# A change to a kernel

A Trainium2 kernel in raw Bass for eight cores. Each change is traced through the code before it is run; then its result is given, and at the end why.

## The inputs

From the reference program:

~~~python
kernel_name = 'mk_rec_standalone_d1_rec_r8_d2cd60'
_drawn_inputs = setup_inputs
def setup_inputs(seed: int=0):
    np.random.seed(seed)
    _w = jnp.asarray
    def _rec_inputs():
        import jax
        import jax.numpy as jnp
        _rk = jax.random.key(seed)
        r_inputs = -7.10856e-05 + 0.999911 * jax.random.normal(jax.random.fold_in(_rk, 1), (2048, 128, 128), jnp.float32)
        return r_inputs
    r_inputs = _rec_inputs()
    def _L0_rec_setup():
        import jax, jax.numpy as jnp
        import numpy as np
        BS, F, E = (512, 128, 128)
        A, NH = (128, 2)
        key = jax.random.key(seed)
        ks = jax.random.split(key, 12)
        s = 0.02
        return {'inputs': jax.random.normal(ks[0], (BS, F, E), dtype=jnp.float32), 'unary_w': jax.random.normal(ks[1], (NH, E), dtype=jnp.float32) * s, 'unary_b': jax.random.normal(ks[2], (NH,), dtype=jnp.float32) * s, 'wq_w': jax.random.normal(ks[3], (A, E), dtype=jnp.float32) * s, 'wq_b': jax.random.normal(ks[4], (A,), dtype=jnp.float32) * s, 'wk_w': jax.random.normal(ks[5], (A, E), dtype=jnp.float32) * s, 'wk_b': jax.random.normal(ks[6], (A,), dtype=jnp.float32) * s, 'wv_w': jax.random.normal(ks[7], (A, E), dtype=jnp.float32) * s, 'wv_b': jax.random.normal(ks[8], (A,), dtype=jnp.float32) * s, 'res_w': jax.random.normal(ks[9], (E, E), dtype=jnp.float32) * s, 'res_b': jax.random.normal(ks[10], (E,), dtype=jnp.float32) * s}
    _L0_rec_all = _L0_rec_setup()
    _L0_rec_in = {k: v for k, v in _L0_rec_all.items() if k in ('unary_w', 'unary_b', 'wq_w', 'wq_b', 'wk_w', 'wk_b', 'wv_w', 'wv_b', 'res_w', 'res_b')}
    del _L0_rec_all
    return {'r_inputs': r_inputs, 'L0_rec_unary_w': _L0_rec_in['unary_w'], 'L0_rec_unary_b': _L0_rec_in['unary_b'], 'L0_rec_wq_w': _L0_rec_in['wq_w'], 'L0_rec_wq_b': _L0_rec_in['wq_b'], 'L0_rec_wk_w': _L0_rec_in['wk_w'], 'L0_rec_wk_b': _L0_rec_in['wk_b'], 'L0_rec_wv_w': _L0_rec_in['wv_w'], 'L0_rec_wv_b': _L0_rec_in['wv_b'], 'L0_rec_res_w': _L0_rec_in['res_w'], 'L0_rec_res_b': _L0_rec_in['res_b']}
def setup_inputs(seed=0):
    import zlib
    import numpy as np
    out = dict(_drawn_inputs(seed))
    spreads = {}
    factors = {'L0_rec_unary_b': 200.0,
     'L0_rec_wq_w': 8.0,
     'L0_rec_wq_b': 8.0,
     'L0_rec_wk_w': 8.0,
     'L0_rec_wk_b': 8.0}
    for name, (base, spread) in spreads.items():
        noise = np.random.default_rng([zlib.crc32(name.encode()), seed]).standard_normal(out[name].shape)
        drawn = base * np.exp(spread * noise) if base else spread * noise
        out[name] = jnp.asarray(drawn.astype(out[name].dtype))
    for name, factor in factors.items():
        out[name] = (out[name] * factor).astype(out[name].dtype)
    return out
~~~

## The kernel

This version passes the check below.

~~~python
from contextlib import ExitStack
import concourse.bass as bass
from concourse import mybir
F32 = mybir.dt.float32
F32R = mybir.dt.float32r
ALU = mybir.AluOpType
ACT = mybir.ActivationFunctionType
AX = mybir.AxisListType
CORES = 8
GROUP = 4
SPAN = 8
QUERY, KEY = 0, 1
def attention_kernel(nc, x, w_qk, w_vru, b_qk, b_vru, out):
    GROUPS, E, _, F = x.shape
    A = w_qk.shape[2]
    VRU = w_vru.shape[1]
    VR = 2 * A
    NH = VRU - VR
    DPH = A // NH
    FH = F // NH
    N = NH * FH
    SPAN_BS = SPAN * GROUP
    INV_SQRT = float(DPH) ** -0.5
    assert NH == 2 and F == E == A == N == 128 and GROUPS % SPAN == 0
    assert INV_SQRT == 0.125
    def exists(t):
        return 0 <= t < GROUPS
    def wait(eng, sem, value):
        if value > 0:
            eng.wait_ge(sem, value)
    with ExitStack() as ctx:
        def sb(name, shape, dtype=F32):
            return ctx.enter_context(nc.sbuf_tensor(name, shape, dtype))
        BANK = 512
        def bank(name, banks=1):
            return ctx.enter_context(nc.psum_tensor(name, [128, banks * BANK], F32))
        def sem(name):
            return ctx.enter_context(nc.semaphore(name))
        X_RING, SPLIT_RING, VR_RING, QK_RING, V_RING, ATTN_RING, ROW_RING, OUT_RING = 6, SPAN + 3, SPAN + 6, 4, 4, 4, 4, 3
        ident = sb("ident", [128, 128])
        wqk = sb("wqk", [E, 2, A])
        wqk_hi = sb("wqk_hi", [E, 2, A], F32R)
        wqk_lo = sb("wqk_lo", [E, 2, A], F32R)
        wvru = sb("wvru", [E, VRU])
        wvru_hi = sb("wvru_hi", [E, VRU], F32R)
        wvru_lo = sb("wvru_lo", [E, VRU], F32R)
        w_mean = sb("w_mean", [E, 2, NH, DPH])
        bqk = sb("bqk", [A, NH, 2])
        b_centred = sb("b_centred", [A, 2])
        ones = sb("ones", [1, F])
        b_row = sb("b_row", [1, VRU])
        bvru = sb("bvru", [F, VRU])
        x_in = sb("x_in", [E, X_RING, GROUP, F])
        x_hi = sb("x_hi", [E, SPLIT_RING, GROUP, F], F32R)
        x_lo = sb("x_lo", [E, SPLIT_RING, GROUP, F], F32R)
        xsum = sb("xsum", [E, 2, NH, SPAN_BS])
        offset = sb("offset", [A, 2, 2, NH, SPAN_BS])
        vr = sb("vr", [F, VR_RING, 2 * NH, GROUP, DPH])
        v = sb("v", [N, V_RING, NH, GROUP, DPH])
        qk = sb("qk", [128, QK_RING, 2, GROUP, NH + 1, FH])
        neg_max = sb("neg_max", [N, 2, NH, GROUP])
        row_sum = sb("row_sum", [N, ROW_RING, NH, GROUP])
        row_inv = sb("row_inv", [N, ROW_RING, NH, GROUP])
        attn = sb("attn", [N, ATTN_RING, NH, GROUP, N])
        attn_t = sb("attn_t", [N, 2, GROUP, NH, N])
        o_sb = sb("o_sb", [F, OUT_RING, GROUP, A])
        u_logit = sb("u_logit", [F, 2, SPAN_BS, NH])
        u_neg_max = sb("u_neg_max", [SPAN_BS, NH])
        u_exp = sb("u_exp", [SPAN_BS, NH, F])
        u_sum = sb("u_sum", [SPAN_BS, NH])
        u_inv = sb("u_inv", [SPAN_BS, NH])
        u_soft = sb("u_soft", [SPAN_BS, NH, NH, FH])
        unary = sb("unary", [N, 2, NH, SPAN_BS])
        vru_banks = bank("vru_banks", 2)
        qk_bank = bank("qk_bank")
        s_banks = bank("s_banks", NH)
        t_banks = bank("t_banks", 2)
        o_bank = bank("o_bank")
        x_loaded = [sem(f"x_loaded{r}") for r in range(X_RING)]
        qk_crossed = [sem(f"qk_crossed{r}") for r in range(QK_RING)]
        v_crossed = [sem(f"v_crossed{r}") for r in range(V_RING // 2)]
        out_stored = [sem(f"out_stored{r}") for r in range(OUT_RING)]
        wvru_loaded, b_row_loaded = sem("wvru_loaded"), sem("b_row_loaded")
        wqk_loaded, bqk_loaded = sem("wqk_loaded"), sem("bqk_loaded")
        ones_ready, b_spread, bvru_ready = sem("ones_ready"), sem("b_spread"), sem("bvru_ready")
        wq_scaled, wqk_hi_ready = sem("wq_scaled"), sem("wqk_hi_ready")
        ident_zeroed, ident_ready = sem("ident_zeroed"), sem("ident_ready")
        constant_step = sem("constant_step")
        wvru_hi_ready, wvru_lo_ready, constants_ready = sem("wvru_hi_ready"), sem("wvru_lo_ready"), sem("constants_ready")
        hi_ready, lo_ready = sem("hi_ready"), sem("lo_ready")
        xsum_ready, xsum_share_ready = sem("xsum_ready"), sem("xsum_share_ready")
        mean_ready, offset_ready = sem("mean_ready"), sem("offset_ready")
        vru_ready, vru_copied = sem("vru_ready"), sem("vru_copied")
        qk_ready, qk_copied = sem("qk_ready"), sem("qk_copied")
        s_ready = sem("s_ready")
        max_ready, exp_done = sem("max_ready"), sem("exp_done")
        inv_ready = sem("inv_ready")
        attn_ready, attn_share_ready = sem("attn_ready"), sem("attn_share_ready")
        attn_t_ready, attn_t_copied = sem("attn_t_ready"), sem("attn_t_copied")
        attn_t_share_copied = sem("attn_t_share_copied")
        o_ready, o_copied = sem("o_ready"), sem("o_copied")
        u_turned, u_max_ready = sem("u_turned"), sem("u_max_ready")
        u_exp_done = sem("u_exp_done")
        u_inv_ready, u_soft_ready = sem("u_inv_ready"), sem("u_soft_ready")
        unary_turned, unary_copied = sem("unary_turned"), sem("unary_copied")
        first_bank = t_banks[:, 0:BANK]
        logits_turned = first_bank[0:SPAN_BS, 0:NH * F].rearrange("p (h n) -> p h n", h=NH)
        means = first_bank[:, 0:2 * NH * SPAN_BS].rearrange("p (w n) -> p w n", w=2)
        weights_turned = first_bank[:, 0:NH * SPAN_BS].rearrange("p (g b) -> p g b", g=NH)
        DMA = 16
        CONSTANTS = 5
        WARM, WARM_ON = 11, 2
        SHARED = 2
        FIRST = -SPAN - 1
        def span(t):
            return t // SPAN + 1
        def lanes(t):
            return slice(t % SPAN * GROUP, (t % SPAN + 1) * GROUP)
        def half(i):
            return slice(i * 64, (i + 1) * 64)
        def value_banks(u, pair):
            return s_banks if u < SPAN and pair == 1 else vru_banks
        def score_banks(c):
            return vru_banks if late(c) and c % 2 == 1 else s_banks
        def shared(c):
            return c >= GROUPS - SHARED
        def on_scalar(u):
            return u in (3, 5, 7, 9, 10, 11)
        def scalar_sums(u):
            return sum(on_scalar(w) for w in range(u + 1))
        def copied_by_vector(d, pair):
            return d in (GROUPS - 4, GROUPS - 3) or (d, pair) == (GROUPS - 1, 1)
        def wait_copied(eng, d, pair):
            if exists(d):
                so_far = [copied_by_vector(i // 2, i % 2) for i in range(2 * d + pair + 1)]
                if copied_by_vector(d, pair):
                    eng.wait_ge(attn_t_share_copied, sum(so_far))
                else:
                    eng.wait_ge(attn_t_copied, len(so_far) - sum(so_far))
        def late(c):
            return c + 2 >= GROUPS - SPAN
        block = ctx.enter_context(nc.Block())
        @block.sync
        def _(sp):
            def load(t):
                sp.dma_start(x_in[:, t % X_RING, :, :], x[t]).then_inc(x_loaded[t % X_RING], DMA)
            def token_values(t):
                sp.wait_ge(vru_copied, 2 * t + 4)
                wait(sp, o_ready, t - V_RING + 2)
                to, of = t % V_RING, t % VR_RING
                for g in range(NH):
                    for h in range(NH):
                        sp.dma_start(v[half(h), to:to + 2, g, :, :],
                                     vr[half(g), of:of + 2, h, :, :]).then_inc(v_crossed[to // 2], DMA)
            sp.dma_start(wvru[:, :], w_vru).then_inc(wvru_loaded, DMA)
            load(0)
            sp.dma_start(b_row[:, :], b_vru.unsqueeze(0)).then_inc(b_row_loaded, DMA)
            load(1)
            sp.dma_start(wqk[:, :, :], w_qk).then_inc(wqk_loaded, DMA)
            load(2)
            sp.dma_start(bqk[:, :, :], b_qk).then_inc(bqk_loaded, DMA)
            for t in range(3, X_RING):
                load(t)
            for s in range(FIRST, GROUPS + 5):
                e, ahead = s - 5, s + SPAN + X_RING
                if exists(s - 3) and s % 2 == 1:
                    token_values(s - 3)
                if exists(e):
                    sp.wait_ge(o_copied, e + 1)
                    sp.dma_start(out[e], o_sb[:, e % OUT_RING, :, :]).then_inc(out_stored[e % OUT_RING], DMA)
                if exists(s):
                    sp.wait_ge(qk_copied, 2 * s + 2)
                    sp.dma_start(qk[half(0), s % QK_RING, :, :, 1, :],
                                 qk[half(1), s % QK_RING, :, :, 0, :]).then_inc(qk_crossed[s % QK_RING], DMA)
                    sp.dma_start(qk[half(1), s % QK_RING, :, :, 1, :],
                                 qk[half(0), s % QK_RING, :, :, 2, :]).then_inc(qk_crossed[s % QK_RING], DMA)
                if ahead >= X_RING and exists(ahead):
                    sp.wait_ge(lo_ready, ahead - X_RING + 1)
                    wait(sp, xsum_ready, ahead - X_RING + 1 - scalar_sums(ahead - X_RING))
                    wait(sp, xsum_share_ready, scalar_sums(ahead - X_RING))
                    load(ahead)
            for r in range(OUT_RING):
                sp.wait_ge(out_stored[r], DMA * ((GROUPS - 1 - r) // OUT_RING + 1))
        @block.gpsimd
        def _(pool):
            nc.gpsimd.memset(ones[:, :], 1.0).then_inc(ones_ready, 1)
            nc.gpsimd.memset(ident[:, :], 0.0).then_inc(ident_zeroed, 1)
            pool.wait_ge(ident_zeroed, 1)
            nc.gpsimd.affine_select(out=ident[:, :], in_=ident[:, :], compare_op=ALU.not_equal, fill=1.0,
                                    base=0, pattern=[[-1, 128]], channel_multiplier=1).then_inc(ident_ready, 1)
            def low_part(a):
                pool.wait_ge(hi_ready, a + 1)
                nc.gpsimd.tensor_tensor(x_lo[:, a % SPLIT_RING, :, :], x_in[:, a % X_RING, :, :],
                                        x_hi[:, a % SPLIT_RING, :, :].bitcast(F32), ALU.subtract).then_inc(lo_ready, 1)
            def weights(c):
                if c % SPAN == 0:
                    pool.wait_ge(unary_copied, span(c))
                for g in range(NH - shared(c)):
                    pool.wait_ge(inv_ready, 2 * c + g + 1)
                    for b in range(GROUP):
                        at = c % SPAN * GROUP + b
                        last = nc.gpsimd.tensor_scalar(
                            attn[:, c % ATTN_RING, g, b, :], attn[:, c % ATTN_RING, g, b, :],
                            row_inv[:, c % ROW_RING, g, b:b + 1], unary[:, c // SPAN % 2, g, at:at + 1], ALU.mult, ALU.add)
                    last.then_inc(attn_ready, 1)
            def constants():
                pool.wait_ge(wqk_hi_ready, 1)
                for r in range(NH):
                    nc.gpsimd.tensor_tensor(w_mean[:, :, r, :], wqk[:, :, 0:DPH], wqk[:, :, DPH:A], ALU.add).then_inc(constants_ready, 1)
                nc.gpsimd.tensor_tensor(wqk_lo[:, :, :], wqk[:, :, :], wqk_hi[:, :, :].bitcast(F32), ALU.subtract).then_inc(constants_ready, 1)
                pool.wait_ge(bqk_loaded, DMA)
                nc.gpsimd.tensor_tensor(b_centred[:, :], bqk[:, 0, :], bqk[:, 1, :], ALU.subtract).then_inc(constant_step, 1)
                pool.wait_ge(constant_step, 1)
                nc.gpsimd.tensor_scalar(b_centred[:, QUERY:KEY], b_centred[:, QUERY:KEY], INV_SQRT / NH, None,
                                        ALU.mult).then_inc(constants_ready, 1)
                nc.gpsimd.tensor_scalar(b_centred[:, KEY:], b_centred[:, KEY:], 1.0 / NH, None, ALU.mult).then_inc(constants_ready, 1)
            for s in range(FIRST, GROUPS + 3):
                if exists(s + SPAN + 1):
                    low_part(s + SPAN + 1)
                if s == FIRST + 3:
                    constants()
                if exists(s - 3):
                    weights(s - 3)
        @block.scalar
        def _(act):
            def high_part(a):
                wait(act, qk_ready, 2 * (a - SPLIT_RING) + 2)
                act.wait_ge(x_loaded[a % X_RING], DMA * (a // X_RING + 1))
                nc.scalar.copy(x_hi[:, a % SPLIT_RING, :, :], x_in[:, a % X_RING, :, :]).then_inc(hi_ready, 1)
            def sums(u):
                for b in range(GROUP):
                    for g in range(NH):
                        at = u % SPAN * GROUP + b
                        if u < SPAN:
                            unused = attn[:, u // 2, g, b, 0:FH]
                        else:
                            unused = attn_t[:, (u - SPAN) // 2 % 2, b, g, half(u % 2)]
                        last = nc.scalar.activation(unused,
                                                    x_in[:, u % X_RING, b, g * FH:(g + 1) * FH], ACT.Copy,
                                                    accum_out=xsum[:, u // SPAN % 2, g, at:at + 1])
                last.then_inc(xsum_share_ready, 1)
            def attn_t_copy(d, pair):
                act.wait_ge(attn_t_ready, 2 * d + pair + 1)
                nc.scalar.copy(attn_t[:, d % 2, 2 * pair:2 * pair + 2, :, :].rearrange("p b g n -> p (b g n)"),
                               t_banks[:, pair * BANK:(pair + 1) * BANK]).then_inc(attn_t_copied, 1)
            def exponentials(c, g):
                act.wait_ge(max_ready, 2 * c + g + 1)
                for b in range(GROUP):
                    last = nc.scalar.activation(
                        attn[:, c % ATTN_RING, g, b, :], score_banks(c)[:, g * BANK + b * N:g * BANK + (b + 1) * N], ACT.Exp,
                        bias=neg_max[:, c % 2, g, b:b + 1], scale=1.0, accum_out=row_sum[:, c % ROW_RING, g, b:b + 1])
                last.then_inc(exp_done, 1)
            for s in range(FIRST, GROUPS):
                a, c, t = s + SPAN + 1, s - 3, s - 4
                if exists(a):
                    high_part(a)
                    if on_scalar(a):
                        sums(a)
                if s == FIRST + 2:
                    act.wait_ge(wqk_loaded, DMA)
                    nc.scalar.mul(wqk[:, QUERY, :], wqk[:, QUERY, :], INV_SQRT).then_inc(wq_scaled, 1)
                    act.wait_ge(wq_scaled, 1)
                    nc.scalar.copy(wqk_hi[:, :, :], wqk[:, :, :]).then_inc(wqk_hi_ready, 1)
                if s % SPAN == 1 and exists(s):
                    act.wait_ge(u_max_ready, span(s))
                    for h in range(NH):
                        nc.scalar.activation(u_exp[:, h, :], logits_turned[:, h, :], ACT.Exp,
                                             bias=u_neg_max[:, h:h + 1], scale=1.0,
                                             accum_out=u_sum[:, h:h + 1]).then_inc(u_exp_done, 1)
                if exists(c):
                    exponentials(c, 0)
                    exponentials(c, 1)
                if exists(t):
                    attn_t_copy(t, 0)
                    attn_t_copy(t, 1)
            for c in (GROUPS - 3, GROUPS - 2, GROUPS - 1):
                exponentials(c, 0)
                exponentials(c, 1)
            attn_t_copy(GROUPS - 2, 0)
            attn_t_copy(GROUPS - 2, 1)
            attn_t_copy(GROUPS - 1, 0)
        @block.vector
        def _(dve):
            dve.wait_ge(wvru_loaded, DMA)
            nc.vector.tensor_copy(wvru_hi[:, :], wvru[:, :]).then_inc(wvru_hi_ready, 1)
            dve.wait_ge(wvru_hi_ready, 1)
            nc.vector.tensor_tensor(wvru_lo[:, :], wvru[:, :], wvru_hi[:, :].bitcast(F32), ALU.subtract).then_inc(wvru_lo_ready, 1)
            dve.wait_ge(b_spread, 1)
            nc.vector.tensor_copy(bvru[:, :], qk_bank[:, 0:VRU]).then_inc(bvru_ready, 1)
            dve.wait_ge(bvru_ready, 1)
            def centre(s, which):
                dve.wait_ge(qk_ready, 2 * s + which + 1)
                nc.vector.tensor_tensor(
                    qk[:, s % QK_RING, which, :, 0:NH + 1:2, :].rearrange("p b g f -> p g b f"),
                    qk_bank[:, :].rearrange("p (b g f) -> p g b f", b=GROUP, g=NH),
                    offset[:, s // SPAN % 2, which, :, lanes(s)].unsqueeze(3).broadcast_to([A, NH, GROUP, FH]),
                    ALU.add).then_inc(qk_copied, 1)
            def sums(u):
                dve.wait_ge(x_loaded[u % X_RING], DMA * (u // X_RING + 1))
                nc.vector.tensor_reduce(xsum[:, u // SPAN % 2, :, lanes(u)].rearrange("p g b -> p b g"),
                                        x_in[:, u % X_RING, :, :].rearrange("p b (g f) -> p b g f", g=NH),
                                        AX.X, ALU.add).then_inc(xsum_ready, 1)
            def values(u, pair):
                dve.wait_ge(vru_ready, 2 * u + pair + 1)
                by_bank = value_banks(u, pair)[:, :].rearrange("p (k n) -> p k n", k=2)
                batches = slice(2 * pair, 2 * pair + 2)
                nc.vector.tensor_tensor(
                    vr[:, u % VR_RING, :, batches, :].rearrange("p c b d -> p b c d"),
                    by_bank[:, :, 0:VR].rearrange("p k (c d) -> p k c d", d=DPH),
                    bvru[:, 0:VR].rearrange("p (c d) -> p c d", d=DPH).unsqueeze(1).broadcast_to([F, 2, 2 * NH, DPH]),
                    ALU.add)
                at = u % SPAN * GROUP + 2 * pair
                nc.vector.tensor_tensor(
                    u_logit[:, u // SPAN % 2, at:at + 2, :], by_bank[:, :, VR:VRU],
                    bvru[:, VR:VRU].unsqueeze(1).broadcast_to([F, 2, NH]), ALU.add).then_inc(vru_copied, 1)
            def maxima(c):
                dve.wait_ge(s_ready, c + 1)
                for g in range(NH):
                    nc.vector.tensor_reduce(neg_max[:, c % 2, g, :],
                                            score_banks(c)[:, g * BANK:(g + 1) * BANK].rearrange("p (b n) -> p b n", b=GROUP),
                                            AX.X, ALU.max, negate=True).then_inc(max_ready, 1)
            def inverse(c, g):
                dve.wait_ge(exp_done, 2 * c + g + 1)
                nc.vector.reciprocal(row_inv[:, c % ROW_RING, g, :], row_sum[:, c % ROW_RING, g, :]).then_inc(inv_ready, 1)
            def weights(c, g):
                dve.wait_ge(inv_ready, 2 * c + g + 1)
                for b in range(GROUP):
                    at = c % SPAN * GROUP + b
                    last = nc.vector.tensor_scalar(
                        attn[:, c % ATTN_RING, g, b, :], attn[:, c % ATTN_RING, g, b, :],
                        row_inv[:, c % ROW_RING, g, b:b + 1], unary[:, c // SPAN % 2, g, at:at + 1], ALU.mult, ALU.add)
                last.then_inc(attn_share_ready, 1)
            def output(d):
                dve.wait_ge(o_ready, d + 1)
                wait(dve, out_stored[d % OUT_RING], DMA * (d // OUT_RING))
                nc.vector.tensor_tensor(
                    o_sb[:, d % OUT_RING, :, :].rearrange("p b (h d) -> p b h d", h=NH),
                    o_bank[:, :].rearrange("p (b h d) -> p b h d", b=GROUP, h=NH),
                    vr[:, d % VR_RING, NH:2 * NH, :, :].rearrange("p h b d -> p b h d"),
                    ALU.add).then_inc(o_copied, 1)
            def attn_t_copy(d, pair):
                dve.wait_ge(attn_t_ready, 2 * d + pair + 1)
                nc.vector.tensor_copy(attn_t[:, d % 2, 2 * pair:2 * pair + 2, :, :].rearrange("p b g n -> p (b g n)"),
                                      t_banks[:, pair * BANK:(pair + 1) * BANK]).then_inc(attn_t_share_copied, 1)
            for s in range(FIRST, GROUPS):
                u, c, d = s + SPAN, s - 3, s - 5
                j = s % SPAN
                if j == 1 and exists(s):
                    dve.wait_ge(u_turned, span(s))
                    nc.vector.tensor_reduce(u_neg_max[:, :], logits_turned,
                                            AX.X, ALU.max, negate=True).then_inc(u_max_ready, 1)
                if j == 3 and exists(s):
                    dve.wait_ge(unary_turned, span(s))
                    nc.vector.tensor_copy(unary[:, s // SPAN % 2, :, :], weights_turned).then_inc(unary_copied, 1)
                if exists(c):
                    maxima(c)
                if j == 0 and exists(s):
                    dve.wait_ge(mean_ready, span(s))
                    wait(dve, qk_copied, 2 * (s - SPAN))
                    nc.vector.scalar_tensor_tensor(
                        offset[:, s // SPAN % 2, :, :, :].rearrange("p w g b -> p w (g b)"),
                        means,
                        -1.0 / N,
                        b_centred[:, :].unsqueeze(2).broadcast_to([A, 2, NH * SPAN_BS]),
                        ALU.mult, ALU.add).then_inc(offset_ready, 1)
                if exists(d):
                    output(d)
                if exists(s):
                    wait(dve, offset_ready, span(s))
                    centre(s, QUERY)
                if exists(c):
                    inverse(c, 0)
                if exists(u):
                    values(u, 0)
                if s == 0:
                    sums(u)
                if exists(s) and exists(u + 1) and not on_scalar(u + 1):
                    sums(u + 1)
                if exists(c):
                    inverse(c, 1)
                if exists(s):
                    centre(s, KEY)
                if exists(u):
                    values(u, 1)
                if j == 1 and exists(s):
                    dve.wait_ge(u_exp_done, 2 * span(s))
                    nc.vector.reciprocal(u_inv[:, :], u_sum[:, :]).then_inc(u_inv_ready, 1)
                    dve.wait_ge(u_inv_ready, span(s))
                    nc.vector.tensor_tensor(
                        u_soft[:, :, :, :].rearrange("p g h f -> p h g f"),
                        u_exp[:, :, :].rearrange("p h (g f) -> p h g f", g=NH),
                        u_inv[:, :].unsqueeze(2).unsqueeze(3).broadcast_to([SPAN_BS, NH, NH, FH]), ALU.mult,
                    ).then_inc(u_soft_ready, 1)
                if s < -1 and not on_scalar(u + 1):
                    sums(u + 1)
            a, b, c, d = range(GROUPS - 4, GROUPS)
            maxima(b)
            output(a - 1)
            attn_t_copy(a, 0)
            inverse(b, 0)
            attn_t_copy(a, 1)
            maxima(c)
            inverse(b, 1)
            maxima(d)
            output(a)
            inverse(c, 0)
            attn_t_copy(b, 0)
            attn_t_copy(b, 1)
            inverse(c, 1)
            weights(c, 1)
            inverse(d, 0)
            output(b)
            inverse(d, 1)
            weights(d, 1)
            output(c)
            attn_t_copy(d, 1)
            output(d)
        @block.tensor
        def _(pe):
            pe.wait_ge(ident_ready, 1)
            for _ in range(WARM):
                nc.tensor.matmul(t_banks[:, 0:N], ident[:, :], ident[:, :], start=True, stop=True)
            pe.wait_ge(ones_ready, 1)
            pe.wait_ge(b_row_loaded, DMA)
            nc.tensor.matmul(qk_bank[:, 0:VRU], ones[:, :], b_row[:, :], start=True, stop=True).then_inc(b_spread, 1)
            for _ in range(WARM_ON):
                nc.tensor.matmul(t_banks[:, 0:N], ident[:, :], ident[:, :], start=True, stop=True)
            pe.wait_ge(wvru_lo_ready, 1)
            def project(s, which):
                wait(pe, qk_copied, 2 * s + which)
                if s == 0 and which == QUERY:
                    pe.wait_ge(bvru_ready, 1)
                hi, lo = (part[:, s % SPLIT_RING, :, :].rearrange("p b f -> p (b f)") for part in (x_hi, x_lo))
                nc.tensor.matmul(qk_bank[:, :], wqk_lo[:, which, :], hi, start=True, stop=False)
                nc.tensor.matmul(qk_bank[:, :], wqk_hi[:, which, :], lo, start=False, stop=False)
                nc.tensor.matmul(qk_bank[:, :], wqk_hi[:, which, :], hi, start=False, stop=True).then_inc(qk_ready, 1)
            def values(u, pair):
                wait(pe, lo_ready, u + 1)
                wait(pe, vru_copied, 2 * u + pair - (u < SPAN))
                for k in range(2):
                    to = value_banks(u, pair)[:, k * BANK:k * BANK + VRU]
                    hi, lo = (part[:, u % SPLIT_RING, 2 * pair + k, :] for part in (x_hi, x_lo))
                    nc.tensor.matmul(to, lo, wvru_hi[:, :], start=True, stop=False)
                    nc.tensor.matmul(to, hi, wvru_lo[:, :], start=False, stop=False)
                    last = nc.tensor.matmul(to, hi, wvru_hi[:, :], start=False, stop=True)
                last.then_inc(vru_ready, 1)
            def scores(c):
                pe.wait_ge(qk_crossed[c % QK_RING], 2 * DMA * (c // QK_RING + 1))
                if late(c):
                    pe.wait_ge(vru_copied, 2 * GROUPS)
                wait(pe, exp_done, 2 * (c - late(c - 1)))
                for b in range(GROUP):
                    for g in range(NH):
                        q, k = (qk[half(g), c % QK_RING, which, b, g:g + 2, :].rearrange("p h f -> p (h f)") for which in (QUERY, KEY))
                        last = nc.tensor.matmul(score_banks(c)[:, g * BANK + b * N:g * BANK + (b + 1) * N], q, k,
                                                start=True, stop=True)
                last.then_inc(s_ready, 1)
            def turn_attn(d, pair):
                shares = max(0, d - (GROUPS - SHARED) + 1)
                pe.wait_ge(attn_ready, 2 * d + 2 - shares)
                wait(pe, attn_share_ready, shares)
                wait_copied(pe, d - 1, pair)
                if pair == 0:
                    first_bank_read(d + 4)
                for b in range(2):
                    for g in range(NH):
                        at = pair * BANK + (b * NH + g) * N
                        last = nc.tensor.transpose(t_banks[:, at:at + N], attn[:, d % ATTN_RING, g, 2 * pair + b, :],
                                                   ident[:, :])
                last.then_inc(attn_t_ready, 1)
            def first_bank_read(s):
                if exists(s) and s % SPAN == 0:
                    pe.wait_ge(offset_ready, span(s))
                if exists(s) and s % SPAN == 1:
                    pe.wait_ge(u_exp_done, 2 * span(s))
                if exists(s) and s % SPAN == 3:
                    pe.wait_ge(unary_copied, span(s))
            def weighted(d):
                pe.wait_ge(v_crossed[d % V_RING // 2], NH * NH * DMA * (d // V_RING + 1))
                wait(pe, o_copied, d)
                for b in range(GROUP):
                    if b % 2 == 0:
                        wait_copied(pe, d, b // 2)
                    for h in range(NH):
                        for g in range(NH):
                            last = nc.tensor.matmul(
                                o_bank[half(g), b * A + h * DPH:b * A + (h + 1) * DPH],
                                attn_t[:, d % 2, b, g, h * FH:(h + 1) * FH], v[:, d % V_RING, g, b, :],
                                start=True, stop=True)
                last.then_inc(o_ready, 1)
            for s in range(FIRST, GROUPS):
                u, c, t, d = s + SPAN, s - 3, s - 4, s - 5
                j = s % SPAN
                if exists(c):
                    scores(c)
                if exists(d):
                    weighted(d)
                if exists(s):
                    project(s, QUERY)
                if exists(u):
                    values(u, 0)
                if exists(t):
                    turn_attn(t, 0)
                    turn_attn(t, 1)
                if exists(s):
                    project(s, KEY)
                if exists(u):
                    values(u, 1)
                if s == -1:
                    pe.wait_ge(constants_ready, CONSTANTS)
                if j == SPAN - 1 and exists(u):
                    pe.wait_ge(xsum_ready, u + 1 - scalar_sums(u))
                    wait(pe, xsum_share_ready, scalar_sums(u))
                    wait_copied(pe, t, 0)
                    for which in (QUERY, KEY):
                        last = nc.tensor.matmul(
                            means[:, which, :],
                            w_mean[:, which, :, :].rearrange("p r d -> p (r d)"),
                            xsum[:, u // SPAN % 2, :, :].rearrange("p g b -> p (g b)"), start=True, stop=True)
                    last.then_inc(mean_ready, 1)
                if j == 0 and exists(s):
                    pe.wait_ge(vru_copied, 2 * (s + SPAN))
                    pe.wait_ge(offset_ready, span(s))
                    wait_copied(pe, t, 0)
                    for h in range(NH):
                        last = nc.tensor.transpose(logits_turned[:, h, :],
                                                   u_logit[:, s // SPAN % 2, :, h], ident[:, :])
                    last.then_inc(u_turned, 1)
                if j == 2 and exists(s):
                    pe.wait_ge(u_soft_ready, span(s))
                    pe.wait_ge(u_exp_done, 2 * span(s))
                    wait_copied(pe, t, 0)
                    for g in range(NH):
                        last = nc.tensor.transpose(weights_turned[:, g, :],
                                                   u_soft[:, g, :, :].rearrange("p h f -> p (h f)"),
                                                   ident[0:SPAN_BS, 0:SPAN_BS])
                    last.then_inc(unary_turned, 1)
            a, b, c, d = range(GROUPS - 4, GROUPS)
            scores(b)
            weighted(a - 1)
            turn_attn(a, 0)
            turn_attn(a, 1)
            scores(c)
            scores(d)
            weighted(a)
            turn_attn(b, 0)
            turn_attn(b, 1)
            weighted(b)
            turn_attn(c, 0)
            turn_attn(c, 1)
            weighted(c)
            turn_attn(d, 0)
            turn_attn(d, 1)
            weighted(d)
def kernel(r_inputs, L0_rec_unary_w, L0_rec_unary_b, L0_rec_wq_w, L0_rec_wq_b, L0_rec_wk_w, L0_rec_wk_b,
           L0_rec_wv_w, L0_rec_wv_b, L0_rec_res_w, L0_rec_res_b):
    import numpy as np
    import concourse.bacc as bacc
    from concourse.bass_utils import run_bass_kernel_spmd
    BS, F, E = r_inputs.shape
    A = L0_rec_wq_w.shape[0]
    groups = BS // CORES // GROUP
    x = np.asarray(r_inputs).reshape(CORES, groups, GROUP, F, E).transpose(0, 1, 4, 2, 3)
    b_own = np.stack([np.asarray(L0_rec_wq_b), np.asarray(L0_rec_wk_b)], axis=1)
    shared = {
        "w_qk": np.stack([np.asarray(L0_rec_wq_w).T, np.asarray(L0_rec_wk_w).T], axis=1),
        "w_vru": np.concatenate([np.asarray(w).T for w in (L0_rec_wv_w, L0_rec_res_w, L0_rec_unary_w)], axis=1),
        "b_qk": np.stack([b_own, np.concatenate([b_own[A // 2:], b_own[:A // 2]], axis=0)], axis=1),
        "b_vru": np.concatenate([np.asarray(b) for b in (L0_rec_wv_b, L0_rec_res_b, L0_rec_unary_b)], axis=0),
    }
    shared = {name: np.ascontiguousarray(a) for name, a in shared.items()}
    in_maps = [{"x": np.ascontiguousarray(x[core])} | shared for core in range(CORES)]
    nc = bacc.Bacc("TRN2", target_bir_lowering=False, num_devices=1)
    args = [nc.dram_tensor(name, a.shape, F32, kind="ExternalInput").ap() for name, a in in_maps[0].items()]
    args.append(nc.dram_tensor("out", (groups, F, GROUP, A), F32, kind="ExternalOutput").ap())
    attention_kernel(nc, *args)
    r = run_bass_kernel_spmd(nc, in_maps, core_ids=list(range(CORES)))
    out = np.stack([r.results[core]["out"] for core in range(CORES)])
    return np.ascontiguousarray(out.transpose(0, 1, 3, 2, 4)).reshape(BS, F, A)
~~~

## The check

Each version is built for the chip and then run in the instruction-level simulator with its race detector on. The run must end, and the outputs must be finite and agree with the reference within bounds. A version can fail by a data race, a semaphore race, a deadlock, NaN or inf, wrong values, a read of memory that it has not written, or a refusal by the build. The simulator fills memory that was never written with NaN and refuses most reads of bytes that still belong to an earlier tile. The race detector takes semaphore waits and drains, with what follows from them, as order. Queue order serves between TensorE's matmuls and transposes, except in the row-tile case below; on another engine it does not order a compute instruction's write after an earlier compute instruction's read, whatever the distance. It also counts as data races, when nothing orders them, two engines on one PSUM bank and 32-partition quadrant, reads included; two matmuls from different row tiles of one tiling mode into one bank and quadrant; and two Pool instructions in which different Q7 cores both read or both write the same 16 partitions, the cores being counted from each operand's start partition. A wait on an engine's compute instruction covers its earlier compute instructions. Most reads of SBUF or PSUM bytes last written under another tensor's name are refused, padding included.

## Change 1, to the kernel above

~~~diff
--- before.py
+++ after.py
@@ -82,6 +82,7 @@
         out_stored = [sem(f"out_stored{r}") for r in range(OUT_RING)]
         wvru_loaded, b_row_loaded = sem("wvru_loaded"), sem("b_row_loaded")
         wqk_loaded, bqk_loaded = sem("wqk_loaded"), sem("bqk_loaded")
+        warm_ready = sem("warm_ready")
         ones_ready, b_spread, bvru_ready = sem("ones_ready"), sem("b_spread"), sem("bvru_ready")
         wq_scaled, wqk_hi_ready = sem("wq_scaled"), sem("wqk_hi_ready")
         ident_zeroed, ident_ready = sem("ident_zeroed"), sem("ident_ready")
@@ -99,6 +100,7 @@
         attn_t_ready, attn_t_copied = sem("attn_t_ready"), sem("attn_t_copied")
         attn_t_share_copied = sem("attn_t_share_copied")
         o_ready, o_copied = sem("o_ready"), sem("o_copied")
+        o_half_ready, o_half_copied = sem("o_half_ready"), sem("o_half_copied")
         u_turned, u_max_ready = sem("u_turned"), sem("u_max_ready")
         u_exp_done = sem("u_exp_done")
         u_inv_ready, u_soft_ready = sem("u_inv_ready"), sem("u_soft_ready")
@@ -109,7 +111,7 @@
         weights_turned = first_bank[:, 0:NH * SPAN_BS].rearrange("p (g b) -> p g b", g=NH)
         DMA = 16
         CONSTANTS = 5
-        WARM, WARM_ON = 11, 2
+        WARM, WARM_ON = 9, 3
         SHARED = 2
         FIRST = -SPAN - 1
         def span(t):
@@ -125,7 +127,7 @@
         def shared(c):
             return c >= GROUPS - SHARED
         def on_scalar(u):
-            return u in (3, 5, 7, 9, 10, 11)
+            return u in (1, 3, 5, 7, 9, 10, 11)
         def scalar_sums(u):
             return sum(on_scalar(w) for w in range(u + 1))
         def copied_by_vector(d, pair):
@@ -153,19 +155,18 @@
                         sp.dma_start(v[half(h), to:to + 2, g, :, :],
                                      vr[half(g), of:of + 2, h, :, :]).then_inc(v_crossed[to // 2], DMA)
             sp.dma_start(wvru[:, :], w_vru).then_inc(wvru_loaded, DMA)
-            load(0)
-            sp.dma_start(b_row[:, :], b_vru.unsqueeze(0)).then_inc(b_row_loaded, DMA)
-            load(1)
-            sp.dma_start(wqk[:, :, :], w_qk).then_inc(wqk_loaded, DMA)
-            load(2)
-            sp.dma_start(bqk[:, :, :], b_qk).then_inc(bqk_loaded, DMA)
-            for t in range(3, X_RING):
+            for t in range(X_RING):
                 load(t)
             for s in range(FIRST, GROUPS + 5):
                 e, ahead = s - 5, s + SPAN + X_RING
                 if exists(s - 3) and s % 2 == 1:
                     token_values(s - 3)
-                if exists(e):
+                if e == GROUPS - 1:
+                    sp.wait_ge(o_half_copied, 1)
+                    sp.dma_start(out[e, :, 0:2, :], o_sb[:, e % OUT_RING, 0:2, :]).then_inc(out_stored[e % OUT_RING], DMA)
+                    sp.wait_ge(o_copied, e + 1)
+                    sp.dma_start(out[e, :, 2:GROUP, :], o_sb[:, e % OUT_RING, 2:GROUP, :]).then_inc(out_stored[e % OUT_RING], DMA)
+                elif exists(e):
                     sp.wait_ge(o_copied, e + 1)
                     sp.dma_start(out[e], o_sb[:, e % OUT_RING, :, :]).then_inc(out_stored[e % OUT_RING], DMA)
                 if exists(s):
@@ -180,7 +181,7 @@
                     wait(sp, xsum_share_ready, scalar_sums(ahead - X_RING))
                     load(ahead)
             for r in range(OUT_RING):
-                sp.wait_ge(out_stored[r], DMA * ((GROUPS - 1 - r) // OUT_RING + 1))
+                sp.wait_ge(out_stored[r], DMA * ((GROUPS - 1 - r) // OUT_RING + 1 + ((GROUPS - 1) % OUT_RING == r)))
         @block.gpsimd
         def _(pool):
             nc.gpsimd.memset(ones[:, :], 1.0).then_inc(ones_ready, 1)
@@ -217,7 +218,7 @@
             for s in range(FIRST, GROUPS + 3):
                 if exists(s + SPAN + 1):
                     low_part(s + SPAN + 1)
-                if s == FIRST + 3:
+                if s == FIRST + 6:
                     constants()
                 if exists(s - 3):
                     weights(s - 3)
@@ -250,6 +251,9 @@
                         attn[:, c % ATTN_RING, g, b, :], score_banks(c)[:, g * BANK + b * N:g * BANK + (b + 1) * N], ACT.Exp,
                         bias=neg_max[:, c % 2, g, b:b + 1], scale=1.0, accum_out=row_sum[:, c % ROW_RING, g, b:b + 1])
                 last.then_inc(exp_done, 1)
+            act.dma_start(b_row[:, :], b_vru.unsqueeze(0)).then_inc(b_row_loaded, DMA)
+            act.dma_start(wqk[:, :, :], w_qk).then_inc(wqk_loaded, DMA)
+            act.dma_start(bqk[:, :, :], b_qk).then_inc(bqk_loaded, DMA)
             for s in range(FIRST, GROUPS):
                 a, c, t = s + SPAN + 1, s - 3, s - 4
                 if exists(a):
@@ -281,6 +285,7 @@
             attn_t_copy(GROUPS - 1, 0)
         @block.vector
         def _(dve):
+            nc.vector.memset(o_sb[:, 0, 0, :], 0.0).then_inc(warm_ready, 1)
             dve.wait_ge(wvru_loaded, DMA)
             nc.vector.tensor_copy(wvru_hi[:, :], wvru[:, :]).then_inc(wvru_hi_ready, 1)
             dve.wait_ge(wvru_hi_ready, 1)
@@ -330,14 +335,18 @@
                         attn[:, c % ATTN_RING, g, b, :], attn[:, c % ATTN_RING, g, b, :],
                         row_inv[:, c % ROW_RING, g, b:b + 1], unary[:, c // SPAN % 2, g, at:at + 1], ALU.mult, ALU.add)
                 last.then_inc(attn_share_ready, 1)
-            def output(d):
-                dve.wait_ge(o_ready, d + 1)
+            def output(d, pair=None):
+                if pair == 0:
+                    dve.wait_ge(o_half_ready, 1)
+                else:
+                    dve.wait_ge(o_ready, d + 1)
                 wait(dve, out_stored[d % OUT_RING], DMA * (d // OUT_RING))
+                batches = slice(0, GROUP) if pair is None else slice(2 * pair, 2 * pair + 2)
                 nc.vector.tensor_tensor(
-                    o_sb[:, d % OUT_RING, :, :].rearrange("p b (h d) -> p b h d", h=NH),
-                    o_bank[:, :].rearrange("p (b h d) -> p b h d", b=GROUP, h=NH),
-                    vr[:, d % VR_RING, NH:2 * NH, :, :].rearrange("p h b d -> p b h d"),
-                    ALU.add).then_inc(o_copied, 1)
+                    o_sb[:, d % OUT_RING, batches, :].rearrange("p b (h d) -> p b h d", h=NH),
+                    o_bank[:, :].rearrange("p (b h d) -> p b h d", b=GROUP, h=NH)[:, batches, :, :],
+                    vr[:, d % VR_RING, NH:2 * NH, batches, :].rearrange("p h b d -> p b h d"),
+                    ALU.add).then_inc(o_half_copied if pair == 0 else o_copied, 1)
             def attn_t_copy(d, pair):
                 dve.wait_ge(attn_t_ready, 2 * d + pair + 1)
                 nc.vector.tensor_copy(attn_t[:, d % 2, 2 * pair:2 * pair + 2, :, :].rearrange("p b g n -> p (b g n)"),
@@ -363,13 +372,15 @@
                         -1.0 / N,
                         b_centred[:, :].unsqueeze(2).broadcast_to([A, 2, NH * SPAN_BS]),
                         ALU.mult, ALU.add).then_inc(offset_ready, 1)
-                if exists(d):
+                if exists(d) and exists(u):
                     output(d)
                 if exists(s):
                     wait(dve, offset_ready, span(s))
                     centre(s, QUERY)
                 if exists(c):
                     inverse(c, 0)
+                if exists(d) and not exists(u):
+                    output(d)
                 if exists(u):
                     values(u, 0)
                 if s == 0:
@@ -396,35 +407,37 @@
             a, b, c, d = range(GROUPS - 4, GROUPS)
             maxima(b)
             output(a - 1)
-            attn_t_copy(a, 0)
             inverse(b, 0)
-            attn_t_copy(a, 1)
             maxima(c)
             inverse(b, 1)
+            attn_t_copy(a, 0)
+            attn_t_copy(a, 1)
             maxima(d)
+            inverse(c, 0)
             output(a)
-            inverse(c, 0)
             attn_t_copy(b, 0)
             attn_t_copy(b, 1)
             inverse(c, 1)
+            inverse(d, 0)
             weights(c, 1)
-            inverse(d, 0)
-            output(b)
             inverse(d, 1)
             weights(d, 1)
+            output(b)
+            attn_t_copy(d, 1)
             output(c)
-            attn_t_copy(d, 1)
-            output(d)
+            output(d, 0)
+            output(d, 1)
         @block.tensor
         def _(pe):
-            pe.wait_ge(ident_ready, 1)
+            pe.wait_ge(warm_ready, 1)
             for _ in range(WARM):
-                nc.tensor.matmul(t_banks[:, 0:N], ident[:, :], ident[:, :], start=True, stop=True)
+                nc.tensor.matmul(t_banks[:, 0:N], o_sb[:, 0, 0, :], o_sb[:, 0, 0, :], start=True, stop=True)
             pe.wait_ge(ones_ready, 1)
             pe.wait_ge(b_row_loaded, DMA)
             nc.tensor.matmul(qk_bank[:, 0:VRU], ones[:, :], b_row[:, :], start=True, stop=True).then_inc(b_spread, 1)
             for _ in range(WARM_ON):
-                nc.tensor.matmul(t_banks[:, 0:N], ident[:, :], ident[:, :], start=True, stop=True)
+                nc.tensor.matmul(t_banks[:, 0:N], o_sb[:, 0, 0, :], o_sb[:, 0, 0, :], start=True, stop=True)
+            pe.wait_ge(ident_ready, 1)
             pe.wait_ge(wvru_lo_ready, 1)
             def project(s, which):
                 wait(pe, qk_copied, 2 * s + which)
@@ -481,6 +494,8 @@
                 for b in range(GROUP):
                     if b % 2 == 0:
                         wait_copied(pe, d, b // 2)
+                    if d == GROUPS - 1 and b == GROUP // 2:
+                        last.then_inc(o_half_ready, 1)
                     for h in range(NH):
                         for g in range(NH):
                             last = nc.tensor.matmul(
@@ -493,10 +508,12 @@
                 j = s % SPAN
                 if exists(c):
                     scores(c)
-                if exists(d):
+                if exists(d) and (exists(u) or not exists(s)):
                     weighted(d)
                 if exists(s):
                     project(s, QUERY)
+                if exists(d) and exists(s) and not exists(u):
+                    weighted(d)
                 if exists(u):
                     values(u, 0)
                 if exists(t):
@@ -538,9 +555,9 @@
             a, b, c, d = range(GROUPS - 4, GROUPS)
             scores(b)
             weighted(a - 1)
+            scores(c)
             turn_attn(a, 0)
             turn_attn(a, 1)
-            scores(c)
             scores(d)
             weighted(a)
             turn_attn(b, 0)
@@ -548,9 +565,9 @@
             weighted(b)
             turn_attn(c, 0)
             turn_attn(c, 1)
-            weighted(c)
             turn_attn(d, 0)
             turn_attn(d, 1)
+            weighted(c)
             weighted(d)
 def kernel(r_inputs, L0_rec_unary_w, L0_rec_unary_b, L0_rec_wq_w, L0_rec_wq_b, L0_rec_wk_w, L0_rec_wk_b,
            L0_rec_wv_w, L0_rec_wv_b, L0_rec_res_w, L0_rec_res_b):
~~~

### Trace

1. Hunks in diff order.
 - New semaphores `warm_ready`, `o_half_ready`, `o_half_copied`.
 - `WARM, WARM_ON` become 9, 3.
 - `on_scalar` gains group 1, touching `attn` slot 0, `xsum` and `xsum_share_ready`.
 - The loads of `b_row`, `wqk` and `bqk` move from the sync queue to the scalar queue.
 - The last group's store is split in two, and the final `out_stored` wait changes.
 - `constants()` moves to `FIRST + 6`.
 - VectorE gets a memset of `o_sb[:, 0, 0, :]`, which the warm matmuls now read.
 - `output` takes a pair; the last `o_bank` evacuation is split.
 - `output`/`weighted` move within late loop trips, and both tails are reordered.

2. Sizes: 2048/8/4 gives GROUPS = 64, FIRST = -9, and the tail names a..d are 60..63.

3. Warm matmuls: who writes `o_sb[:, 0, 0, :]` first? The memset does, with `.then_inc(warm_ready, 1)`, and PE begins with `pe.wait_ge(warm_ready, 1)`. The operands are [128,128] fp32 in SBUF, output in `t_banks`. The next writer of those bytes is output(0), behind `o_ready`, which a later PE matmul raises, so the warm reads are done. `ident_ready` is still waited for before any transpose.

4. Moved loads: each has one consumer wait, and each is intact: `b_row_loaded` on PE, `wqk_loaded` on ScalarE, `bqk_loaded` on Pool. DMAs from ACT are allowed. Nothing precedes them on that queue, so they cannot be stuck.

5. Group 1 sums on ScalarE. At s=-8, a=1: `high_part(1)` waits for `x_loaded[1]`, then `sums(1)` writes scratch `attn[:, 0, g, b, 0:64]`. Does exponentials(0), the next writer of slot 0, come after it by a wait? It waits on `max_ready`, which descends through scores(0), `qk_crossed`, centre and `offset_ready` to `mean_ready`. PE waits `xsum_share_ready` ≥ scalar_sums(7) = 4 before raising that. Ordered.
 Counts: VectorE sums 0, 2, 4, 6 before the first mean, and the wait is 8-4 = 4. load(7) reuses x_in slot 1 and waits `xsum_ready` 2-1 = 1 and the share count 1. Both agree.

6. `constants()` at s=-3: Pool does low_part(6) first, needing load(6), which sync issues at s=-8 after `lo_ready` 1 and `xsum_ready` 1. VectorE's sums(0) runs at s=-9. Nothing there needs the constants; PE asks for five increments only at s=-1. No cycle, and the increments still total 2+1+2 = 5.

7. Late loop, s = 56..63. PE: scores(c), project(s, QUERY), weighted(d), turns, project(s, KEY). VectorE: maxima(c), centre QUERY, inverse(c,0), output(d), and so on. Does inverse(c,0) wait for something behind weighted? It needs exp(c,0), which needs maxima(c), already issued. weighted(d) needs output(d-1) from the previous trip. project KEY needs centre QUERY, which comes before output. No cycle.

8. Tail on PE: scores 61, weighted 59, scores 62, turns 60, scores 63, weighted 60, turns 61, weighted 61, turns 62, turns 63, weighted 62, weighted 63.
 - scores(62) waits `exp_done` 122, so groups through 60; 60 and 62 use s_banks, and scores(63) waits 124 for vru_banks. exp(62) overwrites `attn` slot 2, last read by turn(58), earlier on PE than scores(62).
 - turn(62) wants `attn_ready` 125 and one share; turn(63) wants 126 and two. Pool gives 124+1+1, VectorE gives two. `inv_ready` runs 125, 126, 127, 128 in the new order, matching each `2 * c + g + 1`.
 - turn(63) wants the copies of 62, which ScalarE makes after its exponentials. VectorE's `attn_t_copy(d, 1)` precedes output(62), and PE's turn(63,1) precedes weighted(62). Slot 1 of `attn_t` was last read by weighted(61), earlier on PE.
 No deadlock appears.

9. Split store counts. `o_copied` gets 63 increments from groups 0..62 and one from output(63, 1), so 64, as `e + 1` asks. `out_stored[0]` collects 21 stores, then two halves: 23. The final wait gives 21+1+1 = 23 for r=0. output(63, 1) repeats the wait for 336, a value VectorE already saw before output(63, 0), and the first half store is issued only after that. No ambiguity follows.

10. `last.then_inc(o_half_ready, 1)` at b=2 of group 63: `last` is the final matmul of b=1, which had no increment. VectorE's output(63, 0) waits for it, so columns 0..255 are complete when read. Are the bytes enough, though? `o_bank = bank("o_bank")` is a single 512-column bank. Output(63, 0) reads `o_bank[...][:, batches, :, :]` over all 128 partitions, columns 0..255.

11. What is PE doing then? After b=1 it continues with b=2, 3 into `o_bank[half(g), b * A + ...]`, columns 256..511, partitions 0..63 and 64..127. These are all four quadrants of the same bank. Between them PE waits only in `wait_copied(pe, 63, 1)`. `copied_by_vector(63, 1)` is true, so that is a wait on `attn_t_share_copied`.
 VectorE raises it in `attn_t_copy(d, 1)`, issued before output(62) and output(63, 0). weighted(63) itself already waited for `o_copied` 63, i.e. output(62). So the share wait is met by then and holds nothing back. No PE wait names `o_half_copied`; only sync waits on it.

12. In the other direction, output(63, 0) waits for `o_half_ready` and the store count, neither of which covers the matmuls of b=2, 3. So the VectorE read and those TensorE writes are unordered. The Trainium skill's PSUM page says that a TensorE write and a VectorE read on one bank and quadrant collide even at disjoint columns, and that the hardware does not arbitrate. The check counts this pair as a data race.

13. output(63, 1) waits `o_ready` 64, so it is clean; group 62 and earlier are fully evacuated before the next weighted. The conflict is limited to the last group.

14. Weighing: startup, late loop and tail ordering close without a cycle or a miscount. The remaining fault is the read of half of `o_bank` against matmuls into the other half, with no wait either way on any schedule. The forecast is a data race, a PSUM bank conflict on `o_bank` at group 63.

Verdict before the run: it fails with a data race (chance of passing: 4 in 100).

### Result

The version failed with a data race.

~~~text
PsumBankConflict: PSUM bank conflict (core 0): DVE READ(o_bank) and the earlier PE WRITE(o_bank) both use PSUM bank 7, partitions 0-31, and nothing orders them: the earlier instruction is PE instruction #3260 and engine DVE is only synchronized with PE instructions through #3253.
Prior Instruction I-8707 :  PE Matmult out=[dt.float32@o_bank_set+448:[[512, 64], [1, 64]]] in=[dt.float32@v_set+1728:[[2048, 128], [1, 64]], dt.float32@attn_t_set+1856:[[2048, 128], [1, 64]]] start_tensor_calc=True stop_tensor_calc=True tile_size=(128, 64) tile_position=(0, 0) 
Current Instruction I-4314 : DVE TensorTensor wait:S[out_stored0]>=336 out=[dt.float32@o_sb_set:[[1536, 128], [1, 256]]] in=[dt.float32@o_bank_set:[[512, 128], [1, 256]], dt.float32@vr_set+7680:[[14336, 128], [64, 2], [256, 2], [1, 64]]] op=AluOpType.add  update:S[o_half_copied]++1
~~~

## Trying a fix

Steps 10 to 12 found this fault. PSUM bank 7 is `o_bank`; DVE's `[1, 256]` read is output(63, 0), ordered only through PE #3253 by `o_half_ready`. PE #3260 writes column 448, in batch 3. The second half needs another bank; `qk_bank` is idle after centre(63, KEY).

~~~diff
--- before.py
+++ after.py
@@ -125,4 +125,6 @@
         def score_banks(c):
             return vru_banks if late(c) and c % 2 == 1 else s_banks
+        def output_bank(d, b):
+            return qk_bank if d == GROUPS - 1 and b >= GROUP // 2 else o_bank
         def shared(c):
             return c >= GROUPS - SHARED
@@ -345,5 +347,5 @@
                 nc.vector.tensor_tensor(
                     o_sb[:, d % OUT_RING, batches, :].rearrange("p b (h d) -> p b h d", h=NH),
-                    o_bank[:, :].rearrange("p (b h d) -> p b h d", b=GROUP, h=NH)[:, batches, :, :],
+                    output_bank(d, batches.start)[:, :].rearrange("p (b h d) -> p b h d", b=GROUP, h=NH)[:, batches, :, :],
                     vr[:, d % VR_RING, NH:2 * NH, batches, :].rearrange("p h b d -> p b h d"),
                     ALU.add).then_inc(o_half_copied if pair == 0 else o_copied, 1)
@@ -497,8 +499,9 @@
                     if d == GROUPS - 1 and b == GROUP // 2:
                         last.then_inc(o_half_ready, 1)
+                        pe.wait_ge(qk_copied, 2 * GROUPS)
                     for h in range(NH):
                         for g in range(NH):
                             last = nc.tensor.matmul(
-                                o_bank[half(g), b * A + h * DPH:b * A + (h + 1) * DPH],
+                                output_bank(d, b)[half(g), b * A + h * DPH:b * A + (h + 1) * DPH],
                                 attn_t[:, d % 2, b, g, h * FH:(h + 1) * FH], v[:, d % V_RING, g, b, :],
                                 start=True, stop=True)
~~~

Batches 2 and 3 of group 63 now go to `qk_bank`, so output(63, 0) reads a bank that PE no longer writes. The new wait for `qk_copied` 128 equals all centre increments, issued before the vector tail, so it cannot block. `o_ready` 64 covers the `qk_bank` read. No PSUM is added. The residual risk is the repeated `out_stored[0]` wait: the half store's increment follows the 336 already counted, so it should be safe. Chance of passing: 91 in 100.

The patched version passed the check.

The run confirms that the patched version passes the check; it was not run on a chip. The patch cures the fault and keeps the split store and the overlap. Its wait for `qk_copied` is redundant: `scores(63)` already waits for `qk_crossed`, whose DMAs follow 128. "The second half needs another bank" holds only if the overlap stays: a PE wait for `o_half_copied` would also order the pair. No hunk was tested alone.

## Why change 1 failed

The deciding rule, stated by the check and the Trainium skill's PSUM page, goes by bank and quadrant, so disjoint columns do not help. The passing kernel had one `output(d)` behind `o_ready`, after all sixteen matmuls. A chip would be harmed if the accesses coincide: the skill page measures `PSUM_COLLISION` and wrong reads for such a pair. No chip run is shown.

The trace in hindsight. The forecast before the run was right, with the right cause; steps 10 to 12 decided it. Step 11's claim that "the share wait is met by then and holds nothing back" agrees with the code: `attn_t_copy(d, 1)` is issued before `output(c)`, whose `o_copied` increment makes 63, and `weighted(63)` waits for 63 before its first matmul.

The counts in steps 5, 8 and 9 recount correctly: 4 shared sums, `attn_ready` 125 and 126, a final store count of 23 for `out_stored[0]`.

The failed run stops at this pair, but the patched version keeps the startup, late-loop and tail orders, and passed, so for the simulator those doubts are settled.

To carry over. When an evacuation of a PSUM bank is split so that VectorE or ScalarE starts after part of the matmuls, check whether the remaining matmuls write the same bank and 32-partition quadrants with no wait that puts them after the read; a semaphore covering the columns read is not enough.
